# A change to a kernel

A Trainium2 kernel in raw Bass. Each change is traced through the code before it is run; then its result is given, and at the end why.

## The kernel

This version passes the check below. Parts that the changes do not touch are left out, as marked.

~~~python
from contextlib import ExitStack
import concourse.bass as bass
from concourse import mybir
F32 = mybir.dt.float32
F32R = mybir.dt.float32r
BF16 = mybir.dt.bfloat16
I32 = mybir.dt.int32
U32 = mybir.dt.uint32
ALU = mybir.AluOpType
ACT = mybir.ActivationFunctionType
AX = mybir.AxisListType
ds = bass.ds
P = 128
TOP = 2
GT = 7
EPS = 1e-5
SLOPE = 0.01
A_STEPS = 17
B_STEPS = 34
GUESS = float(0x5F3759DF)
AHEAD = 3
XR = 4
RING = 4
N_FOLD = 4
FAR = 1.0e6
def padded_nodes(n):
    return -(-n // (P * GT)) * P * GT
def pieces(n, experts):
    most = (TOP * n + experts * (P - 1)) // P
    least = -(-TOP * n // P)
    tiles = most + most % 2
    return tiles, tiles - least
def back(i, ring=RING):
    return ring if i >= ring else i + GT - max(k for k in range(GT) if k % ring == i)
class Steps:
    def __init__(self, engine, sem, per_group=0):
        self.engine, self.sem, self.per = engine, sem, per_group
        self.base, self.n = 0, 0
    def begin(self, g):
        self.base, self.n = g * self.per, 0
    def end(self):
        assert self.n == self.per, (self.n, self.per)
    def did(self, ins):
        ins.then_inc(self.sem, 1)
        self.n += 1
    def wait(self):
        self.engine.wait_ge(self.sem, self.base + self.n)
def gnn_moe(nc, n, x, edges, gw, attn_l, attn_r, gate_w, gate_b, w1, b1, w2, b2, out):
    D = x.shape[1]
    H, DH = attn_l.shape
    E = gate_w.shape[1]
    HID = w1.shape[2]
    KC = D // P
    HC = HID // P
    NP = padded_nodes(n)
    GROUPS = NP // (P * GT)
    TILES, DUMMIES = pieces(n, E)
    ROW = D + 1 + E
    TOK, CW = D, D + 1
    CAP = NP + P
    XS_ROWS = E * CAP + DUMMIES * P
    assert E == GROUPS + 1
    ZEROS = 16 * (-(-DUMMIES // GT) - (-(1 + DUMMIES) // GT))
    assert out.shape[0] == NP + P * (1 + DUMMIES)
    WIDTH = KC * HID
    assert WIDTH == HC * D
    XW = D + H
    xs = nc.dram_tensor("dispatched_rows", [XS_ROWS, ROW], F32).ap()
    table = nc.dram_tensor("transformed_rows", [NP, XW], F32).ap()
    src_scores = nc.dram_tensor("src_scores", [NP, H], F32).ap()
    with ExitStack() as ctx:
        def sb(name, shape, dt=F32):
            return ctx.enter_context(nc.sbuf_tensor(name, shape, dt))
        def sem(name):
            return ctx.enter_context(nc.semaphore(name))
        bank = [ctx.enter_context(nc.psum_tensor(f"bank{i}", [P, 512], F32)) for i in range(8)]
# ... lines 77 to 85 left out
        tokid = sb("tokid", [P, NP // P], I32)
        far = sb("far", [P, NP // P])
# ... lines 88 to 95 left out
        gatew = sb("gatew", [P, KC, E])
        gateb = sb("gateb", [P, E])
        edge = sb("edge", [P, GROUPS, 2 * GT], I32)
        edge_g = sb("edge_g", [P, 2 * GT], I32)
        turned = sb("turned", [P, RING, D])
        NODES, XTS = GT * D, GT * (D + 2 * H)
        BIASES = max(2 * NODES, NODES + GT * XW)
        shared = sb("shared", [P, max(2 * NODES + 2 * XTS, BIASES + E * HID)])
        xa = [shared[:, k * NODES:(k + 1) * NODES].rearrange("p (t d) -> p t d", t=GT) for k in range(2)]
        xt = [shared[:, 2 * NODES + k * XTS:2 * NODES + (k + 1) * XTS].rearrange("p (t d) -> p t d", t=GT)
              for k in range(2)]
        al = sb("al", [P, GROUPS, GT * H])
        xg = xa[0]
        gx = shared[:, NODES:NODES + GT * XW].rearrange("p (t d) -> p t d", t=GT)
        a_scale = sb("a_scale", [P, 2, GT])
        gal = sb("gal", [P, GT, H])
        attnl, attnr = turned[:, 0, :], turned[:, 1, :]
        rows = sb("rows", [P, GT, ROW])
        st = sb("st", [P, GT, 6])
        ln = [sb(f"ln_{i}", [P, GT]) for i in range(10)]
        sc = sb("sc", [P, GT, H])
        lr = sb("lr", [P, GT, H])
        hm = sb("hm", [P, GT])
        he = sb("he", [P, GT, H])
        hsum = sb("hsum", [P, GT])
        hrec = sb("hrec", [P, GT])
        alpha = sb("alpha", [P, GT, H])
        prod = sb("prod", [P, 2, D])
# ... lines 124 to 132 left out
        erec = sb("erec", [P, GT])
        pr = sb("pr", [P, GT, E])
        pm = sb("pm", [P, GT, E])
        mask = sb("mask", [P, GT, TOP, E])
        both = sb("both", [P, GT, E])
        both16 = sb("both16", [P, GT, E], BF16)
        rank = sb("rank", [P, GT, E])
        mrank = sb("mrank", [P, GT, TOP, E])
        posf = sb("posf", [P, GT, TOP])
        posi = sb("posi", [P, GT, TOP], I32)
        filled = sb("filled", [P, E])
        filled_i = sb("filled_i", [1, E], I32)
        cnt = sb("cnt", [1, E])
        cnt_i = sb("cnt_i", [1, E], I32)
        nt_i = sb("nt_i", [1, E], I32)
        nt = sb("nt", [1, E])
        upto = sb("upto", [1, E])
        TE = TILES * E
        ge = w1s[0:1, 0:TE].rearrange("p (j e) -> p j e", e=E)
        gn = w2s[0:1, 0:TE].rearrange("p (j e) -> p j e", e=E)
        tf = prod[0:1, :, :].rearrange("p s d -> p (s d)")[:, 0:4 * TILES].rearrange("p (k j) -> p k j", k=4)
        ti = sb("ti", [1, 4, TILES], I32)
        hb = shared[:, 0:2 * HID].rearrange("p (s m) -> p s m", s=2)
        b2bc = shared[:, 2 * HID:2 * HID + E * D]
        assert 2 * HID + E * D <= BIASES
        yb = prod
        xin = rows
        xin_flat = rows[:, :, :].rearrange("p s m -> p (s m)")
        b1bc = shared[:, BIASES:BIASES + E * HID]
        xThi = sb("xThi", [P, 2, KC * P], F32R)
        xTlo = sb("xTlo", [P, 2, KC * P], F32R)
        hThi = sb("hThi", [P, 2, HID], F32R)
        hTlo = sb("hTlo", [P, 2, HID], F32R)
        cwring = sb("cwring", [P, TILES])
        toknow = sb("toknow", [P, XR], I32)
# ... lines 168 to 170 left out
        s_settled, s_sp_settled = sem("s_settled"), sem("s_sp_settled")
        a_in, a_store = [sem(f"a_in{i}") for i in range(2)], [sem(f"a_store{i}") for i in range(2)]
        a_rstd, a_turn, a_turned, a_xt, a_out, a_al, a_steps, a_alstore = (
            sem(k) for k in ("a_rstd", "a_turn", "a_turned", "a_xt", "a_out", "a_al", "a_steps", "a_alstore"))
        s_sums, s_centred = sem("s_sums"), sem("s_centred")
        s_gath = [sem(f"s_gath{i}") for i in range(GT)]
        s_scat = [sem(f"s_scat{i}") for i in range(GT)]
        s_edge_g, s_steps, s_b1 = sem("s_edge_g"), sem("s_steps"), sem("s_b1")
        s_harg, s_hexp, s_alpha = sem("s_harg"), sem("s_hexp"), sem("s_alpha")
        s_prod, s_msg, s_x2, s_rstd = sem("s_prod"), sem("s_msg"), sem("s_x2"), sem("s_rstd")
        s_nr, s_t2, s_e2, s_gate = sem("s_nr"), sem("s_t2"), sem("s_e2"), sem("s_gate")
        s_garg, s_gexp, s_both, s_ranks = sem("s_garg"), sem("s_gexp"), sem("s_both"), sem("s_ranks")
        s_pos, s_cw = sem("s_pos"), sem("s_cw")
        s_xin, s_out = sem("s_xin"), sem("s_out")
# ... lines 185 to 191 left out
        LAST = GROUPS - 1
        def tile_rows(dram, g):
            r = g * (GT * P)
            part = dram[r:r + GT * P, :] if isinstance(g, int) else dram[ds(r, GT * P), :]
            return part.rearrange("(p t) c -> p t c", p=P)
        def node_groups(engine, body):
            body(0, 0, 0)
            body(1, 1, 0)
            with engine.Fori(1, GROUPS // 2) as k:
                body(2 * k, 0, k)
                body(2 * k + 1, 1, k)
            body(LAST, 0, LAST // 2)
        def slot_used(g, i, ring=RING):
            return not (isinstance(g, int) and g == 0 and i < ring)
        @block.sync
        def _(sp):
            sp.dma_start(edge[:, :, :], edges).then_inc(s_edge, 16)
            def load_x(g):
                sp.dma_start(xg[:, :, :], tile_rows(x, g)).then_inc(s_xin, 16)
            def load_expert(e):
                a = w1[e:e + 1] if isinstance(e, int) else w1[ds(e, 1)]
                b = w2[e:e + 1] if isinstance(e, int) else w2[ds(e, 1)]
                sp.dma_start(w1s[:, :].rearrange("p (c m) -> p c m", c=KC),
                             a.rearrange("e (c p) m -> p (e c) m", p=P)).then_inc(s_w, 16)
                sp.dma_start(w2s[:, :].rearrange("p (c m) -> p c m", c=HC),
                             b.rearrange("e (c p) m -> p (e c) m", p=P)).then_inc(s_w, 16)
            sp.dma_start(wcat[:, :, 0:D], gw.rearrange("(c p) m -> p c m", p=P)).then_inc(s_vw, 16)
            sp.dma_start(attnl[:, :], attn_l.rearrange("h d -> (h d)").partition_broadcast(P)).then_inc(s_vw, 16)
            sp.dma_start(attnr[:, :], attn_r.rearrange("h d -> (h d)").partition_broadcast(P)).then_inc(s_vw, 16)
            sp.dma_start(xa[0], tile_rows(x, 0)).then_inc(a_in[0], 16)
            sp.dma_start(xa[1], tile_rows(x, 1)).then_inc(a_in[1], 16)
            load_expert(0)
            sp.dma_start(gatew[:, :, :], gate_w.rearrange("(c p) m -> p c m", p=P)).then_inc(s_bias, 16)
            sp.dma_start(gateb[:, :], gate_b.partition_broadcast(P)).then_inc(s_bias, 16)
            def settle():
                sp.sem_inc(s_sp_settled, 1)
            def a_group(g, s, h):
                if not (isinstance(g, int) and g + 2 >= GROUPS):
                    sp.wait_ge(a_turn, GT * (g + 1))
                    settle()
                    sp.wait_ge(a_rstd, g + 1)
                    sp.dma_start(xa[s], tile_rows(x, g + 2)).then_inc(a_in[s], 16)
                sp.wait_ge(a_out, GT * (g + 1))
                sp.dma_start(tile_rows(table, g), xt[s][:, :, 0:XW]).then_inc(a_store[s], 16)
            a_group(0, 0, 0)
            a_group(1, 1, 0)
# ... lines 238 to 240 left out
            for g in range(GROUPS - GROUPS % 2 - 2, GROUPS):
                a_group(g, g % 2, g // 2)
            sp.wait_ge(a_al, GROUPS)
            sp.dma_start(src_scores.rearrange("(g p t) h -> p g (t h)", g=GROUPS, p=P), al[:, :, :]
                         ).then_inc(a_alstore, 16)
            load_x(0)
            def group(g, last):
                if isinstance(g, int) and g == 0:
                    for s in range(2):
                        sp.wait_ge(a_store[s], 16 * ((GROUPS + 1 - s) // 2))
                    sp.dma_start(b1bc, b1.rearrange("e m -> (e m)").partition_broadcast(P)).then_inc(s_b1, 16)
                sp.wait_ge(s_wlo, 2 * (g + 1))
                load_expert(g + 1)
                sp.wait_ge(s_x2, GT * (g + 1))
                sp.dma_start(tile_rows(out, g), xg[:, :, :]).then_inc(s_out, 16)
                if not last:
                    sp.wait_ge(s_out, 16 * (g + 1))
                    settle()
                    sp.wait_ge(s_nr, GT * (g + 1))
                    sp.wait_ge(s_t2, GT * (g + 1))
                    load_x(g + 1)
            group(0, False)
            with sp.Fori(1, LAST) as g:
                group(g, False)
            group(LAST, True)
            sp.wait_ge(s_out, 16 * GROUPS)
            sp.wait_ge(s_tables, 1)
            sp.dma_start(b2bc, b2.rearrange("e m -> (e m)").partition_broadcast(P)).then_inc(s_b1, 16)
            sp.wait_ge(s_pool, 1)
            for e in range(E):
                r = sp.value_load(filled_i[0:1, e:e + 1], min_val=e * CAP, max_val=e * CAP + NP)
                sp.dma_start(xs[ds(r, P), :], padrow[:, :]).then_inc(s_pads, 16)
            sp.wait_ge(s_pads, 16 * E)
            sp.wait_ge(s_zero, ZEROS)
            for i in range(GT):
                sp.wait_ge(s_scat[i], 32 * GROUPS)
            def load_tile(j, s):
                if not (isinstance(j, int) and j < XR):
                    sp.wait_ge(p_xT, j - XR + 1)
                    sp.wait_ge(p_cw, j - XR + 1)
                    sp.wait_ge(p_tok, j - XR + 1)
                r = sp.value_load(ti[0:1, 1, ds(j, 1)], min_val=0, max_val=XS_ROWS - P)
                sp.dma_start(xin[:, s, :], xs[ds(r, P), :]).then_inc(p_xin[s], 16)
            for j in range(XR):
                load_tile(j, j)
# ... lines 286 to 291 left out
        def _(pool):
            pool.memset(rows[:, :, :], 0.0).then_inc(s_const, 1)
            pool.memset(padrow[:, :], 0.0).then_inc(s_const, 1)
            pool.memset(ident[:, :], 0.0).then_inc(s_const, 1)
# ... lines 296 to 298 left out
            pool.memset(one8[:, :], 1.0).then_inc(s_const, 1)
            pool.iota(tokid[:, :], [[P * GT, GROUPS], [1, GT]], base=0, channel_multiplier=GT).then_inc(s_const, 1)
            pool.memset(keep[:, :], 1.0).then_inc(s_const, 1)
            pool.memset(far[:, :], 0.0).then_inc(s_const, 1)
            pool.iota(iota_e[:, :], [[1, E]], base=0, channel_multiplier=0,
                      allow_small_or_imprecise_dtypes=True).then_inc(s_const, 1)
            pool.iota(region0[:, :], [[CAP, E]], base=0, channel_multiplier=0,
                      allow_small_or_imprecise_dtypes=True).then_inc(s_const, 1)
            pool.iota(filled[:, :], [[CAP, E]], base=0, channel_multiplier=0,
                      allow_small_or_imprecise_dtypes=True).then_inc(s_const, 1)
            pool.iota(iota_j[:, :], [[1, TILES]], base=0, channel_multiplier=0,
                      allow_small_or_imprecise_dtypes=True).then_inc(s_const, 1)
            pool.wait_ge(s_const, 14)
            pool.affine_select(ident[:, :], ident[:, :], [[1, P]], ALU.not_equal, 1.0, base=0,
# ... lines 313 to 319 left out
            pool.iota(rows[:, :, TOK:TOK + 1].bitcast(I32), [[P, GT], [1, 1]], base=NP,
                      channel_multiplier=1).then_inc(s_const, 1)
            pool.iota(padrow[:, TOK:TOK + 1].bitcast(I32), [[1, 1]], base=NP, channel_multiplier=1).then_inc(s_pool, 1)
            pool.wait_ge(s_edge, 16)
            def settle():
                pool.sem_inc(s_settled, 1)
            def gathers(g, first):
                if not first:
                    for i in range(GT):
                        pool.wait_ge(s_gath[i], 32 * g)
                at = edge[:, g, :] if isinstance(g, int) else edge[:, ds(g, 1), :].rearrange("p a t -> p (a t)")
                pool.tensor_copy(edge_g[:, :], at).then_inc(s_edge_g, 1)
                pool.wait_ge(s_edge_g, g + 1)
                for i in range(GT):
                    if not first:
                        pool.wait_ge(s_prod, GT * (g - 1) + i + 1)
                    settle()
                    pool.indirect_dma_start(gx[:, i, :], None, table,
                                            bass.IndirectOffsetOnAxis(edge_g[:, i:i + 1], 0)).then_inc(s_gath[i], 16)
                    pool.indirect_dma_start(gal[:, i, :], None, src_scores,
                                            bass.IndirectOffsetOnAxis(edge_g[:, GT + i:GT + i + 1], 0)
                                            ).then_inc(s_gath[i], 16)
            def scatters(g):
                pool.wait_ge(s_nr, GT * (g + 1))
                settle()
                pool.wait_ge(s_pos, g + 1)
                settle()
                for i in range(GT):
                    for k in range(TOP):
                        pool.indirect_dma_start(xs, bass.IndirectOffsetOnAxis(posi[:, i, k:k + 1], 0), rows[:, i, :],
                                                None, bounds_check=XS_ROWS - 1, oob_is_err=False
                                                ).then_inc(s_scat[i], 16)
            pool.wait_ge(s_const, 19)
            for t0 in range(0, DUMMIES, GT):
                m = min(GT, DUMMIES - t0)
                pool.dma_start(xs[E * CAP + t0 * P:E * CAP + (t0 + m) * P, :].rearrange("(t p) c -> p t c", p=P),
                               rows[:, 0:m, :]).then_inc(s_zero, 16)
            for t0 in range(0, 1 + DUMMIES, GT):
                m = min(GT, 1 + DUMMIES - t0)
                pool.dma_start(out[NP + t0 * P:NP + (t0 + m) * P, :].rearrange("(t p) c -> p t c", p=P),
                               rows[:, 0:m, 0:D]).then_inc(s_zero, 16)
            def set_apart(g, s, h):
                pool.wait_ge(a_out, GT * (g + 1))
                pool.tensor_copy(al[:, g, :].rearrange("p (t h) -> p t h", t=GT) if isinstance(g, int)
                                 else al[:, ds(g, 1), :].rearrange("p a (t h) -> p (a t) h", t=GT),
                                 xt[s][:, :, XW:XW + H]).then_inc(a_al, 1)
            node_groups(pool, set_apart)
            for s in range(2):
                pool.wait_ge(a_store[s], 16 * ((GROUPS + 1 - s) // 2))
            pool.wait_ge(a_alstore, 16)
            gathers(0, True)
            gathers(1, False)
            scatters(0)
            with pool.Fori(1, LAST) as g:
                gathers(g + 1, False)
                scatters(g)
            scatters(LAST)
            pool.wait_ge(s_tables, 1)
            pool.wait_ge(s_out, 16 * GROUPS)
            pool.wait_ge(s_zero, ZEROS)
            def half(j):
                return j // 2 if isinstance(j, int) else j >> 1
            def keep_tokens(j, i):
                n_load = j // XR + 1 if isinstance(j, int) else (j >> 2) + 1
                pool.wait_ge(p_xin[i], 16 * n_load)
                settle()
                pool.tensor_copy(toknow[:, i:i + 1], xin[:, i, TOK:TOK + 1].bitcast(I32)).then_inc(p_tok, 1)
            def add_tile(j, i, ahead=True):
                s = i % 2
                first = isinstance(j, int) and j < 2
# ... lines 390 to 404 left out
                pool.indirect_dma_start(out, bass.IndirectOffsetOnAxis(toknow[:, i:i + 1], 0), yb[:, s, :], None,
                                        compute_op=ALU.add).then_inc(p_add[s], 16)
            keep_tokens(0, 0)
            keep_tokens(1, 1)
# ... lines 409 to 418 left out
        def _(act):
            def split_high(e):
                act.wait_ge(s_w, 32 * (e + 1))
                act.activation(w1hi[:, ds(e * (KC * HID), KC * HID)], w1s[:, :], ACT.Copy).then_inc(s_whi, 1)
                act.activation(w2hi[:, ds(e * (HC * D), HC * D)], w2s[:, :], ACT.Copy).then_inc(s_whi, 1)
            def a_group(g, s, h):
                if isinstance(g, int) and g == 1:
                    split_high(0)
                def turned_out(i):
                    n_tile = GT * g + i + 1
                    act.wait_ge(a_turn, n_tile)
                    if slot_used(g, i):
                        act.wait_ge(a_xt, n_tile - back(i))
                    act.activation(turned[:, i % RING, :], bank[i % RING][:, 0:D], ACT.Copy).then_inc(a_turned, 1)
                def product_out(i):
                    act.wait_ge(a_xt, GT * g + i + 1)
                    if i == 0:
                        act.wait_ge(a_rstd, g + 1)
                    act.activation(xt[s][:, i, :], bank[RING + i % RING][:, 0:D + 2 * H], ACT.Copy,
                                   scale=a_scale[:, s, i:i + 1]).then_inc(a_out, 1)
                for i in range(GT):
                    turned_out(i)
                    if i == 1 and not (isinstance(g, int) and g < 2):
                        act.wait_ge(a_store[s], 16 * h)
                        act.wait_ge(a_al, g - 1)
                    if i:
                        product_out(i - 1)
                product_out(GT - 1)
            node_groups(act, a_group)
            def group(g):
                first = isinstance(g, int) and g == 0
                act.wait_ge(s_harg, g + 1)
                act.activation(he[:, :, :], he[:, :, :], ACT.Exp).then_inc(s_hexp, 1)
                act.wait_ge(s_alpha, g + 1)
                def weigh_heads(i):
                    if slot_used(g, i, 2):
                        act.wait_ge(s_msg, GT * g + i + 1 - back(i, 2))
                    for k in range(H):
                        at = slice(k * DH, (k + 1) * DH)
                        ins = act.activation(prod[:, i % 2, at], gx[:, i, at], ACT.Copy, scale=alpha[:, i, k:k + 1])
                    ins.then_inc(s_prod, 1)
                def turned_out(i):
                    act.wait_ge(s_t2, GT * g + i + 1)
                    if slot_used(g, i):
                        act.wait_ge(s_gate, GT * g + i + 1 - back(i))
                    act.activation(turned[:, i % RING, :], bank[i % RING][:, 0:D], ACT.Copy).then_inc(s_e2, 1)
                LAG = 3
                for i in range(GT + LAG):
                    if i < GT:
                        weigh_heads(i)
                    if i >= LAG:
                        turned_out(i - LAG)
                split_high(g + 1)
                act.wait_ge(s_rstd, g + 1)
                if first:
                    act.wait_ge(s_zero, ZEROS)
                for i in range(GT):
                    if not first:
                        act.wait_ge(s_scat[i], 32 * g)
                    act.activation(rows[:, i, 0:D], xg[:, i, :], ACT.Identity, bias=ln[8][:, i:i + 1],
                                   scale=ln[6][:, i:i + 1]).then_inc(s_nr, 1)
                act.wait_ge(s_garg, g + 1)
                act.activation(ex[:, :, :], em[:, :, :], ACT.Exp).then_inc(s_gexp, 1)
            group(0)
            with act.Fori(1, GROUPS) as g:
                group(g)
            def half(j):
                return j // 2 if isinstance(j, int) else j >> 1
            def x_high(j, s):
                act.wait_ge(p_xT, j + 1)
                if not isinstance(j, int) or j >= 2:
                    act.wait_ge(p_h, j - 1)
                act.activation(xThi[:, s, :], bank[0][:, 0:D], ACT.Copy).then_inc(p_xhi, 1)
            def gelu(j, s):
                act.wait_ge(p_bias, j + 1)
                act.activation(hb[:, s, :], hb[:, s, :], ACT.Gelu).then_inc(p_gelu, 1)
            def h_high(j, s):
                act.wait_ge(p_hT, j + 1)
                if not isinstance(j, int) or j >= 2:
                    act.wait_ge(p_y, j - 1)
                act.activation(hThi[:, s, :], bank[3 + s][:, :], ACT.Copy).then_inc(p_hhi, 1)
            def y_out(j, s):
                act.wait_ge(p_yb, j + 1)
                act.activation(yb[:, s, :], yb[:, s, :], ACT.Copy, scale=cwring[:, ds(j, 1)]).then_inc(p_yout, 1)
            x_high(0, 0)
            gelu(0, 0)
            x_high(1, 1)
            def step(j, s):
                if not (isinstance(j, int) and j + 1 >= TILES):
                    x_high(j + 1, 1 - s)
                gelu(j, s)
                h_high(j - 1, 1 - s)
                if not isinstance(j, int) or j >= 2:
                    y_out(j - 2, s)
# ... lines 513 to 524 left out
        def _(dve):
            def split_low(e, which):
                at = ds(e * (KC * HID), KC * HID)
                hi, lo, stage = ((w1hi, w1lo, w1s), (w2hi, w2lo, w2s))[which]
                dve.wait_ge(s_whi, 2 * e + 1 + which)
                dve.tensor_tensor(lo[:, at], stage[:, :], hi[:, at].bitcast(F32), ALU.subtract).then_inc(s_wlo, 1)
            dve.wait_ge(s_vw, 48)
            fold = Steps(dve, s_fold)
# ... lines 533 to 539 left out
            FOLDS = fold.n
# ... lines 541 to 543 left out
            for c in range(KC):
                dve.scalar_tensor_tensor(wcat[:, c, :], bank[7][:, 0:D + 2 * H], -1.0 / D, wcat[:, c, :], ALU.mult,
                                         ALU.add).then_inc(s_centred, 1)
                dve.scalar_tensor_tensor(gatew[:, c, :], bank[6][:, 0:E], -1.0 / D, gatew[:, c, :], ALU.mult,
                                         ALU.add).then_inc(s_centred, 1)
            def variance(t):
                msum, md, vs, mean, md2, vs2, veps = (ln[k][:, :] for k in (0, 1, 2, 3, 4, 9, 5))
                dve.tensor_tensor(vs, st[:, :, 2], st[:, :, 5], ALU.add)
                t.did(dve.tensor_tensor(md, st[:, :, 1], st[:, :, 4], ALU.subtract))
                dve.tensor_tensor(msum, st[:, :, 1], st[:, :, 4], ALU.add)
                t.wait()
                t.did(dve.tensor_tensor(md2, md, md, ALU.mult))
                t.did(dve.tensor_scalar(vs2, vs, 1.0 / D, EPS, ALU.mult, ALU.add))
                t.wait()
                t.did(dve.scalar_tensor_tensor(veps, md2, 0.25, vs2, ALU.mult, ALU.add))
                t.did(dve.tensor_scalar(mean, msum, 0.5, None, ALU.mult))
                t.wait()
            def rstd(t, result, free=None):
                minus_half, square, part_, veps, guess, r = (ln[k] for k in (1, 2, 4, 5, 6, 7))
                t.did(dve.tensor_scalar(guess[:, :].bitcast(I32), veps[:, :].bitcast(I32), 1, None,
# ... lines 564 to 589 left out
                def free():
                    if not (isinstance(g, int) and g < 2):
                        dve.wait_ge(a_out, GT * (g - 1))
                rstd(ta, a_scale[:, s, :], free)
                dve.sem_inc(a_rstd, 1)
                ta.end()
                if isinstance(g, int) and g == 1:
                    split_low(0, 0)
                    split_low(0, 1)
            node_groups(dve, a_group)
            t = Steps(dve, s_steps, B_STEPS)
            def group(g):
                first = isinstance(g, int) and g == 0
                t.begin(g)
                for i in range(GT):
                    dve.wait_ge(s_gath[i], 32 * (g + 1))
                t.did(dve.tensor_tensor(sc[:, :, :], gx[:, :, D:XW], gal[:, :, :], ALU.add))
                t.wait()
                t.did(dve.scalar_tensor_tensor(lr[:, :, :], sc[:, :, :], SLOPE, sc[:, :, :], ALU.mult, ALU.max))
                t.wait()
                t.did(dve.tensor_reduce(hm[:, :], lr[:, :, :], AX.X, ALU.max))
                t.wait()
                dve.tensor_tensor(he[:, :, :], lr[:, :, :], hm[:, :].unsqueeze(2).to_broadcast([P, GT, H]),
# ... lines 613 to 621 left out
                def heads(i):
                    dve.wait_ge(s_prod, GT * g + i + 1)
                    dve.tensor_reduce(msg[:, i % RING, :], prod[:, i % 2, :].rearrange("p (h d) -> p d h", h=H),
                                      AX.X, ALU.add).then_inc(s_msg, 1)
                def residual(i):
                    dve.wait_ge(s_msg, GT * g + i + 1)
                    xv = xg[:, i, :].rearrange("p (h d) -> p h d", h=H)
                    dve.tensor_tensor(xv, xv, msg[:, i % RING, :].unsqueeze(1).to_broadcast([P, H, DH]), ALU.add
                                      ).then_inc(s_x2, 1)
# ... lines 631 to 674 left out
                dve.wait_ge(s_gexp, g + 1)
                dve.tensor_tensor(pr[:, :, :], ex[:, :, :], both[:, :, :], ALU.mult)
                t.did(dve.tensor_reduce(esum[:, :], ex[:, :, :], AX.X, ALU.add))
                t.wait()
                t.did(dve.reciprocal(erec[:, :], esum[:, :]))
                t.wait()
                if first:
                    dve.wait_ge(s_zero, ZEROS)
                else:
                    for i in range(GT):
                        dve.wait_ge(s_scat[i], 32 * g)
                dve.tensor_copy(rows[:, 0:GT, TOK].bitcast(I32), tokid[:, at])
                dve.tensor_tensor(rows[:, 0:GT, CW:ROW], pr[:, :, :], erec[:, :].unsqueeze(2).to_broadcast([P, GT, E]),
                                  ALU.mult).then_inc(s_cw, 1)
                dve.wait_ge(s_ranks, g + 1)
                t.did(dve.tensor_tensor(rank[:, :, :], bank[6][:, 0:GT * E].rearrange("p (t e) -> p t e", e=E),
                                        filled[:, :].unsqueeze(1).to_broadcast([P, GT, E]), ALU.add))
                t.wait()
                dve.tensor_tensor(filled[:, :], bank[6][:, 64:64 + E], filled[:, :], ALU.add)
                t.did(dve.tensor_tensor(mrank[:, :, :, :], mask[:, :, :, :],
                                        rank[:, :, :].unsqueeze(2).to_broadcast([P, GT, TOP, E]), ALU.mult))
                t.wait()
                t.did(dve.tensor_reduce(posf[:, :, :], mrank[:, :, :, :], AX.X, ALU.add))
                t.wait()
                dve.tensor_tensor(posi[:, :, :], posf[:, :, :], far[:, at].unsqueeze(2).to_broadcast([P, GT, TOP]),
                                  ALU.add).then_inc(s_pos, 1)
                t.end()
            group(0)
            with dve.Fori(1, GROUPS) as g:
                group(g)
            u = Steps(dve, s_tab)
            dve.wait_ge(s_wlo, 2 * E)
            dve.tensor_copy(filled_i[:, :], filled[0:1, :])
            u.did(dve.tensor_tensor(cnt[:, :], filled[0:1, :], region0[0:1, :], ALU.subtract))
            u.wait()
            u.did(dve.tensor_scalar(cnt_i[:, :], cnt[:, :], float(P - 1), None, ALU.add))
# ... lines 711 to 733 left out
            dve.scalar_tensor_tensor(ti[:, 3, 0:TILES - AHEAD], ti[:, 0, AHEAD:], float(E), ti[:, 0, 0:TILES - AHEAD],
                                     ALU.mult, ALU.add)
            dve.tensor_scalar(ti[:, 2, :], tf[:, 1, :], 2.0, None, ALU.max).then_inc(s_tables, 1)
            def expert(j):
                return dve.value_load(ti[0:1, 0, ds(j, 1)], min_val=0, max_val=E - 1)
            def add_bias1(j, s, e):
                dve.wait_ge(p_h, j + 1)
                if not isinstance(j, int) or j >= 2:
                    dve.wait_ge(p_hT, j - 1)
                dve.tensor_tensor(hb[:, s, :], bank[1 + s][:, :], b1bc[:, ds(e * HID, HID)],
                                  ALU.add).then_inc(p_bias, 1)
                slot = j % XR if isinstance(j, int) else j & (XR - 1)
                dve.tensor_copy(cwring[:, ds(j, 1)], xin_flat[:, ds(slot * ROW + CW + e, 1)]).then_inc(p_cw, 1)
            def add_bias2(j, s, e, first):
                dve.wait_ge(p_y, j + 1)
                if not first:
                    dve.wait_ge(p_add[s], 16 * half(j))
                dve.tensor_tensor(yb[:, s, :], bank[5 + s][:, 0:D], b2bc[:, ds(e * D, D)], ALU.add).then_inc(p_yb, 1)
            def x_low(j, s):
                dve.wait_ge(p_xhi, j + 1)
                dve.tensor_tensor(xTlo[:, s, :], bank[0][:, 0:D], xThi[:, s, :].bitcast(F32),
                                  ALU.subtract).then_inc(p_xlo, 1)
            def h_low(j, s):
                dve.wait_ge(p_hhi, j + 1)
                dve.tensor_tensor(hTlo[:, s, :], bank[3 + s][:, :], hThi[:, s, :].bitcast(F32),
                                  ALU.subtract).then_inc(p_hlo, 1)
            def half(j):
                return j // 2 if isinstance(j, int) else j >> 1
            dve.wait_ge(s_b1, 32)
            x_low(0, 0)
            add_bias1(0, 0, expert(0))
            x_low(1, 1)
            def step(j, s, e, load_next=True):
                add_bias1(j, s, e)
                start = isinstance(j, int) and j < 2
                e_back = None if start else expert(j - 2)
                if not (isinstance(j, int) and j + 1 >= TILES):
                    x_low(j + 1, 1 - s)
                if not start:
                    add_bias2(j - 2, s, e_back, isinstance(j, int) and j < 4)
                e_next = expert(j + 1) if load_next else None
                h_low(j - 1, 1 - s)
                return e_next
# ... lines 777 to 790 left out
        def _(pe):
# ... lines 792 to 794 left out
            def transpose_pair(to, src):
                for c in range(KC):
                    ins = pe.transpose(to[:, c * P:(c + 1) * P], src[:, c * P:(c + 1) * P], ident[:, :])
                return ins
            for c in range(KC):
                pe.matmul(bank[7][:, 0:D + 2 * H], ones32[:, :], wcat[:, c, :], start=c == 0, stop=c == KC - 1)
            for c in range(KC):
                ins = pe.matmul(bank[6][:, 0:E], ones32[:, :], gatew[:, c, :], start=c == 0, stop=c == KC - 1)
            ins.then_inc(s_sums, 1)
            def a_group(g, s, h):
                def product(i):
                    pe.wait_ge(a_turned, GT * g + i + 1)
                    if isinstance(g, int) and g == 0 and i == 0:
                        pe.wait_ge(s_centred, 2 * KC)
                    if slot_used(g, i):
                        pe.wait_ge(a_out, GT * g + i + 1 - back(i))
                    for c in range(KC):
                        ins = pe.matmul(bank[RING + i % RING][:, 0:D + 2 * H], turned[:, i % RING, c * P:(c + 1) * P],
                                        wcat[:, c, :], start=c == 0, stop=c == KC - 1)
                    ins.then_inc(a_xt, 1)
                for i in range(GT):
                    if i == 0:
# ... lines 817 to 824 left out
            def gate(g, i):
                pe.wait_ge(s_e2, GT * g + i + 1)
                for c in range(KC):
                    ins = pe.matmul(bank[5][:, i * E:(i + 1) * E], turned[:, i % RING, c * P:(c + 1) * P],
                                    gatew[:, c, :], start=c == 0, stop=c == KC - 1)
                ins.then_inc(s_gate, 1)
            def group(g):
                for i in range(GT):
                    pe.wait_ge(s_x2, GT * g + i + 1)
                    if slot_used(g, i):
                        pe.wait_ge(s_e2, GT * g + i + 1 - back(i))
                    transpose_pair(bank[i % RING], xg[:, i, :]).then_inc(s_t2, 1)
                    if i:
                        gate(g, i - 1)
                gate(g, GT - 1)
                pe.wait_ge(s_both, g + 1)
                r = bank[6][:, 0:GT * E].rearrange("p (t e) -> p t e", e=E)
                pe.matmul(r, upper[:, :], both16[:, :, :], start=True, stop=False)
                for i in range(GT - 1):
                    m = GT - 1 - i
                    pe.matmul(r[:, i + 1:GT, :], ones[:, :], both16[:, i:i + 1, :].to_broadcast([P, m, E]),
                              start=False, stop=i == GT - 2)
                for i in range(GT):
                    ins = pe.matmul(bank[6][:, 64:64 + E], ones[:, :], both16[:, i, :], start=i == 0, stop=i == GT - 1)
                ins.then_inc(s_ranks, 1)
            group(0)
            with pe.Fori(1, GROUPS) as g:
                group(g)
            def half(j):
                return j // 2 if isinstance(j, int) else j >> 1
            def turn_x(j, i):
                n_load = j // XR + 1 if isinstance(j, int) else (j >> 2) + 1
                pe.wait_ge(p_xin[i], 16 * n_load)
                if not isinstance(j, int) or j >= 1:
                    pe.wait_ge(p_xlo, j)
                transpose_pair(bank[0], xin[:, i, 0:D]).then_inc(p_xT, 1)
            def weights(of, base, start, width):
                return of[:, start:start + (E - 1) * WIDTH + width][:, ds(base, width)]
            def first_product(j, s, base, between=None):
                pe.wait_ge(p_xhi, j + 1)
                o = bank[1 + s][:, :]
# ... lines 866 to 871 left out
                for c in range(KC):
                    ins = pe.matmul(o, xTlo[:, s, c * P:(c + 1) * P], weights(w1hi, base, c * HID, HID), start=False,
                                    stop=c == KC - 1)
                ins.then_inc(p_h, 1)
                return result
            def turn_h(j, s):
                pe.wait_ge(p_gelu, j + 1)
                for c in range(HC):
                    ins = pe.transpose(bank[3 + s][:, c * P:(c + 1) * P], hb[:, s, c * P:(c + 1) * P], ident[:, :])
                ins.then_inc(p_hT, 1)
            def second_product(j, s, base):
                pe.wait_ge(p_hhi, j + 1)
# ... lines 884 to 891 left out
                for c in range(HC):
                    ins = pe.matmul(o, hTlo[:, s, c * P:(c + 1) * P], weights(w2hi, base, c * D, D), start=False,
                                    stop=c == HC - 1)
                ins.then_inc(p_y, 1)
            def places(j):
                pair = pe.value_load(ti[0:1, 3, ds(j, 1)], min_val=0, max_val=E * E - 1)
                return (pair & (E - 1)) * WIDTH, ((pair >> (E.bit_length() - 1)) & (E - 1)) * WIDTH
            def place(j):
                return places(j)[0]
# ... lines 901 to 907 left out
            def step(j, i, now, end=False):
                s = i % 2
                on = not isinstance(j, int)
                here, ahead = now
                if on or j + AHEAD < TILES:
                    turn_x(j + AHEAD, (i + AHEAD) % XR)
                second_product(j, s, here)
                if on or j + 1 < TILES:
                    turn_h(j + 1, 1 - s)
                if on or j + AHEAD < TILES:
                    return first_product(j + AHEAD, 1 - s, ahead, None if end else lambda: places(j + 1))
                return places(j + 1) if j + 1 < TILES else None
# ... lines 920 to 930 left out
def kernel(x, src, dst, L0_gnn_weight, L0_gnn_attn_l, L0_gnn_attn_r, L0_ffn_gate_w, L0_ffn_gate_b, L0_ffn_W1,
# ... lines 932 to 939 left out
    def by_tile(index):
        a = np.pad(np.asarray(index)[:n], (0, pad)).reshape(-1, P, GT)
        return a.transpose(1, 0, 2)
# ... lines 943 to 956 left out
    args = [nc.dram_tensor(k, a.shape, mybir.dt.from_np(a.dtype), kind="ExternalInput").ap()
            for k, a in arrays.items()]
    rows = n + pad + P * (1 + pieces(n, experts)[1])
    out = nc.dram_tensor("out", (rows, x.shape[1]), F32, kind="ExternalOutput").ap()
# ... lines 961 to 964 left out
~~~

## The check

Each version is built for the chip and then run in the instruction-level simulator with its race detector on. The run must end, and the outputs must be finite and agree with the reference within bounds. A version can fail by a data race, a semaphore race, a deadlock, NaN or inf, wrong values, a read of memory that it has not written, or a refusal by the build. The simulator fills memory that was never written with NaN and refuses most reads of bytes that still belong to an earlier tile. The race detector takes semaphore waits and drains, with what follows from them, as order. Queue order serves between TensorE's matmuls and transposes, except in the row-tile case below; on another engine it does not order a compute instruction's write after an earlier compute instruction's read, whatever the distance. It also counts as data races, when nothing orders them, two engines on one PSUM bank and 32-partition quadrant, reads included; two matmuls from different row tiles of one tiling mode into one bank and quadrant; and two Pool instructions in which different Q7 cores both read or both write the same 16 partitions, the cores being counted from each operand's start partition. A wait on an engine's compute instruction covers its earlier compute instructions. Most reads of SBUF or PSUM bytes last written under another tensor's name are refused, padding included.

## Change 1, to the kernel above

~~~diff
--- before.py
+++ after.py
@@ -59,6 +59,7 @@
     TOK, CW = D, D + 1
     CAP = NP + P
     XS_ROWS = E * CAP + DUMMIES * P
+    assert GROUPS % 2 == 1 and GROUPS >= 5
     assert E == GROUPS + 1
     ZEROS = 16 * (-(-DUMMIES // GT) - (-(1 + DUMMIES) // GT))
     assert out.shape[0] == NP + P * (1 + DUMMIES)
@@ -99,18 +100,21 @@
         edge_g = sb("edge_g", [P, 2 * GT], I32)
         turned = sb("turned", [P, RING, D])
         NODES, XTS = GT * D, GT * (D + 2 * H)
-        BIASES = max(2 * NODES, NODES + GT * XW)
-        shared = sb("shared", [P, max(2 * NODES + 2 * XTS, BIASES + E * HID)])
+        shared = sb("shared", [P, max(2 * NODES + 2 * XTS, NODES + 2 * GT * XW + GT * ROW,
+                                      2 * HID + E * (D + HID))])
         xa = [shared[:, k * NODES:(k + 1) * NODES].rearrange("p (t d) -> p t d", t=GT) for k in range(2)]
         xt = [shared[:, 2 * NODES + k * XTS:2 * NODES + (k + 1) * XTS].rearrange("p (t d) -> p t d", t=GT)
               for k in range(2)]
         al = sb("al", [P, GROUPS, GT * H])
         xg = xa[0]
-        gx = shared[:, NODES:NODES + GT * XW].rearrange("p (t d) -> p t d", t=GT)
+        gx = [shared[:, NODES + k * GT * XW:NODES + (k + 1) * GT * XW].rearrange("p (t d) -> p t d", t=GT)
+              for k in range(2)]
         a_scale = sb("a_scale", [P, 2, GT])
-        gal = sb("gal", [P, GT, H])
+        gal = sb("gal", [P, 2, GT, H])
         attnl, attnr = turned[:, 0, :], turned[:, 1, :]
         rows = sb("rows", [P, GT, ROW])
+        R1 = NODES + 2 * GT * XW
+        out_rows = [rows, shared[:, R1:R1 + GT * ROW].rearrange("p (t d) -> p t d", t=GT)]
         st = sb("st", [P, GT, 6])
         ln = [sb(f"ln_{i}", [P, GT]) for i in range(10)]
         sc = sb("sc", [P, GT, H])
@@ -139,7 +143,7 @@
         rank = sb("rank", [P, GT, E])
         mrank = sb("mrank", [P, GT, TOP, E])
         posf = sb("posf", [P, GT, TOP])
-        posi = sb("posi", [P, GT, TOP], I32)
+        posi = sb("posi", [P, 2, GT, TOP], I32)
         filled = sb("filled", [P, E])
         filled_i = sb("filled_i", [1, E], I32)
         cnt = sb("cnt", [1, E])
@@ -154,11 +158,10 @@
         ti = sb("ti", [1, 4, TILES], I32)
         hb = shared[:, 0:2 * HID].rearrange("p (s m) -> p s m", s=2)
         b2bc = shared[:, 2 * HID:2 * HID + E * D]
-        assert 2 * HID + E * D <= BIASES
+        b1bc = shared[:, 2 * HID + E * D:2 * HID + E * (D + HID)]
         yb = prod
         xin = rows
         xin_flat = rows[:, :, :].rearrange("p s m -> p (s m)")
-        b1bc = shared[:, BIASES:BIASES + E * HID]
         xThi = sb("xThi", [P, 2, KC * P], F32R)
         xTlo = sb("xTlo", [P, 2, KC * P], F32R)
         hThi = sb("hThi", [P, 2, HID], F32R)
@@ -174,7 +177,7 @@
             sem(k) for k in ("a_rstd", "a_turn", "a_turned", "a_xt", "a_out", "a_al", "a_steps", "a_alstore"))
         s_sums, s_centred = sem("s_sums"), sem("s_centred")
         s_gath = [sem(f"s_gath{i}") for i in range(GT)]
-        s_scat = [sem(f"s_scat{i}") for i in range(GT)]
+        s_scat = [[sem(f"s_scat{s}_{i}") for i in range(GT)] for s in range(2)]
         s_edge_g, s_steps, s_b1 = sem("s_edge_g"), sem("s_steps"), sem("s_b1")
         s_harg, s_hexp, s_alpha = sem("s_harg"), sem("s_hexp"), sem("s_alpha")
         s_prod, s_msg, s_x2, s_rstd = sem("s_prod"), sem("s_msg"), sem("s_x2"), sem("s_rstd")
@@ -245,10 +248,6 @@
                          ).then_inc(a_alstore, 16)
             load_x(0)
             def group(g, last):
-                if isinstance(g, int) and g == 0:
-                    for s in range(2):
-                        sp.wait_ge(a_store[s], 16 * ((GROUPS + 1 - s) // 2))
-                    sp.dma_start(b1bc, b1.rearrange("e m -> (e m)").partition_broadcast(P)).then_inc(s_b1, 16)
                 sp.wait_ge(s_wlo, 2 * (g + 1))
                 load_expert(g + 1)
                 sp.wait_ge(s_x2, GT * (g + 1))
@@ -263,9 +262,13 @@
             with sp.Fori(1, LAST) as g:
                 group(g, False)
             group(LAST, True)
+            sp.wait_ge(s_prod, GT * GROUPS)
+            for i in range(GT):
+                sp.wait_ge(s_scat[1][i], 32 * (GROUPS // 2))
+            sp.dma_start(b1bc, b1.rearrange("e m -> (e m)").partition_broadcast(P)).then_inc(s_b1, 16)
             sp.wait_ge(s_out, 16 * GROUPS)
+            sp.dma_start(b2bc, b2.rearrange("e m -> (e m)").partition_broadcast(P)).then_inc(s_b1, 16)
             sp.wait_ge(s_tables, 1)
-            sp.dma_start(b2bc, b2.rearrange("e m -> (e m)").partition_broadcast(P)).then_inc(s_b1, 16)
             sp.wait_ge(s_pool, 1)
             for e in range(E):
                 r = sp.value_load(filled_i[0:1, e:e + 1], min_val=e * CAP, max_val=e * CAP + NP)
@@ -273,7 +276,7 @@
             sp.wait_ge(s_pads, 16 * E)
             sp.wait_ge(s_zero, ZEROS)
             for i in range(GT):
-                sp.wait_ge(s_scat[i], 32 * GROUPS)
+                sp.wait_ge(s_scat[0][i], 32 * ((GROUPS + 1) // 2))
             def load_tile(j, s):
                 if not (isinstance(j, int) and j < XR):
                     sp.wait_ge(p_xT, j - XR + 1)
@@ -323,32 +326,32 @@
             pool.wait_ge(s_edge, 16)
             def settle():
                 pool.sem_inc(s_settled, 1)
-            def gathers(g, first):
-                if not first:
+            def gathers(g, s):
+                if not isinstance(g, int) or g > 0:
                     for i in range(GT):
                         pool.wait_ge(s_gath[i], 32 * g)
                 at = edge[:, g, :] if isinstance(g, int) else edge[:, ds(g, 1), :].rearrange("p a t -> p (a t)")
                 pool.tensor_copy(edge_g[:, :], at).then_inc(s_edge_g, 1)
                 pool.wait_ge(s_edge_g, g + 1)
                 for i in range(GT):
-                    if not first:
-                        pool.wait_ge(s_prod, GT * (g - 1) + i + 1)
+                    if not isinstance(g, int) or g > 1:
+                        pool.wait_ge(s_prod, GT * (g - 2) + i + 1)
                     settle()
-                    pool.indirect_dma_start(gx[:, i, :], None, table,
+                    pool.indirect_dma_start(gx[s][:, i, :], None, table,
                                             bass.IndirectOffsetOnAxis(edge_g[:, i:i + 1], 0)).then_inc(s_gath[i], 16)
-                    pool.indirect_dma_start(gal[:, i, :], None, src_scores,
+                    pool.indirect_dma_start(gal[:, s, i, :], None, src_scores,
                                             bass.IndirectOffsetOnAxis(edge_g[:, GT + i:GT + i + 1], 0)
                                             ).then_inc(s_gath[i], 16)
-            def scatters(g):
+            def scatters(g, s):
                 pool.wait_ge(s_nr, GT * (g + 1))
                 settle()
                 pool.wait_ge(s_pos, g + 1)
                 settle()
                 for i in range(GT):
                     for k in range(TOP):
-                        pool.indirect_dma_start(xs, bass.IndirectOffsetOnAxis(posi[:, i, k:k + 1], 0), rows[:, i, :],
-                                                None, bounds_check=XS_ROWS - 1, oob_is_err=False
-                                                ).then_inc(s_scat[i], 16)
+                        pool.indirect_dma_start(xs, bass.IndirectOffsetOnAxis(posi[:, s, i, k:k + 1], 0),
+                                                out_rows[s][:, i, :], None, bounds_check=XS_ROWS - 1, oob_is_err=False
+                                                ).then_inc(s_scat[s][i], 16)
             pool.wait_ge(s_const, 19)
             for t0 in range(0, DUMMIES, GT):
                 m = min(GT, DUMMIES - t0)
@@ -367,13 +370,15 @@
             for s in range(2):
                 pool.wait_ge(a_store[s], 16 * ((GROUPS + 1 - s) // 2))
             pool.wait_ge(a_alstore, 16)
-            gathers(0, True)
-            gathers(1, False)
-            scatters(0)
-            with pool.Fori(1, LAST) as g:
-                gathers(g + 1, False)
-                scatters(g)
-            scatters(LAST)
+            for g in range(3):
+                gathers(g, g % 2)
+            with pool.Fori(0, (GROUPS - 3) // 2) as k:
+                scatters(2 * k, 0)
+                gathers(2 * k + 3, 1)
+                scatters(2 * k + 1, 1)
+                gathers(2 * k + 4, 0)
+            for g in range(GROUPS - 3, GROUPS):
+                scatters(g, g % 2)
             pool.wait_ge(s_tables, 1)
             pool.wait_ge(s_out, 16 * GROUPS)
             pool.wait_ge(s_zero, ZEROS)
@@ -445,8 +450,7 @@
                         product_out(i - 1)
                 product_out(GT - 1)
             node_groups(act, a_group)
-            def group(g):
-                first = isinstance(g, int) and g == 0
+            def group(g, s, h):
                 act.wait_ge(s_harg, g + 1)
                 act.activation(he[:, :, :], he[:, :, :], ACT.Exp).then_inc(s_hexp, 1)
                 act.wait_ge(s_alpha, g + 1)
@@ -455,7 +459,7 @@
                         act.wait_ge(s_msg, GT * g + i + 1 - back(i, 2))
                     for k in range(H):
                         at = slice(k * DH, (k + 1) * DH)
-                        ins = act.activation(prod[:, i % 2, at], gx[:, i, at], ACT.Copy, scale=alpha[:, i, k:k + 1])
+                        ins = act.activation(prod[:, i % 2, at], gx[s][:, i, at], ACT.Copy, scale=alpha[:, i, k:k + 1])
                     ins.then_inc(s_prod, 1)
                 def turned_out(i):
                     act.wait_ge(s_t2, GT * g + i + 1)
@@ -470,18 +474,16 @@
                         turned_out(i - LAG)
                 split_high(g + 1)
                 act.wait_ge(s_rstd, g + 1)
-                if first:
+                if isinstance(g, int) and g == 0:
                     act.wait_ge(s_zero, ZEROS)
                 for i in range(GT):
-                    if not first:
-                        act.wait_ge(s_scat[i], 32 * g)
-                    act.activation(rows[:, i, 0:D], xg[:, i, :], ACT.Identity, bias=ln[8][:, i:i + 1],
+                    if not isinstance(g, int) or g > 1:
+                        act.wait_ge(s_scat[s][i], 32 * h)
+                    act.activation(out_rows[s][:, i, 0:D], xg[:, i, :], ACT.Identity, bias=ln[8][:, i:i + 1],
                                    scale=ln[6][:, i:i + 1]).then_inc(s_nr, 1)
                 act.wait_ge(s_garg, g + 1)
                 act.activation(ex[:, :, :], em[:, :, :], ACT.Exp).then_inc(s_gexp, 1)
-            group(0)
-            with act.Fori(1, GROUPS) as g:
-                group(g)
+            node_groups(act, group)
             def half(j):
                 return j // 2 if isinstance(j, int) else j >> 1
             def x_high(j, s):
@@ -598,12 +600,11 @@
                     split_low(0, 1)
             node_groups(dve, a_group)
             t = Steps(dve, s_steps, B_STEPS)
-            def group(g):
-                first = isinstance(g, int) and g == 0
+            def group(g, s, h):
                 t.begin(g)
                 for i in range(GT):
                     dve.wait_ge(s_gath[i], 32 * (g + 1))
-                t.did(dve.tensor_tensor(sc[:, :, :], gx[:, :, D:XW], gal[:, :, :], ALU.add))
+                t.did(dve.tensor_tensor(sc[:, :, :], gx[s][:, :, D:XW], gal[:, s, :, :], ALU.add))
                 t.wait()
                 t.did(dve.scalar_tensor_tensor(lr[:, :, :], sc[:, :, :], SLOPE, sc[:, :, :], ALU.mult, ALU.max))
                 t.wait()
@@ -678,13 +679,13 @@
                 t.wait()
                 t.did(dve.reciprocal(erec[:, :], esum[:, :]))
                 t.wait()
-                if first:
+                if isinstance(g, int) and g == 0:
                     dve.wait_ge(s_zero, ZEROS)
-                else:
+                if not isinstance(g, int) or g > 1:
                     for i in range(GT):
-                        dve.wait_ge(s_scat[i], 32 * g)
-                dve.tensor_copy(rows[:, 0:GT, TOK].bitcast(I32), tokid[:, at])
-                dve.tensor_tensor(rows[:, 0:GT, CW:ROW], pr[:, :, :], erec[:, :].unsqueeze(2).to_broadcast([P, GT, E]),
+                        dve.wait_ge(s_scat[s][i], 32 * h)
+                dve.tensor_copy(out_rows[s][:, 0:GT, TOK].bitcast(I32), tokid[:, at])
+                dve.tensor_tensor(out_rows[s][:, 0:GT, CW:ROW], pr[:, :, :], erec[:, :].unsqueeze(2).to_broadcast([P, GT, E]),
                                   ALU.mult).then_inc(s_cw, 1)
                 dve.wait_ge(s_ranks, g + 1)
                 t.did(dve.tensor_tensor(rank[:, :, :], bank[6][:, 0:GT * E].rearrange("p (t e) -> p t e", e=E),
@@ -696,12 +697,10 @@
                 t.wait()
                 t.did(dve.tensor_reduce(posf[:, :, :], mrank[:, :, :, :], AX.X, ALU.add))
                 t.wait()
-                dve.tensor_tensor(posi[:, :, :], posf[:, :, :], far[:, at].unsqueeze(2).to_broadcast([P, GT, TOP]),
+                dve.tensor_tensor(posi[:, s, :, :], posf[:, :, :], far[:, at].unsqueeze(2).to_broadcast([P, GT, TOP]),
                                   ALU.add).then_inc(s_pos, 1)
                 t.end()
-            group(0)
-            with dve.Fori(1, GROUPS) as g:
-                group(g)
+            node_groups(dve, group)
             u = Steps(dve, s_tab)
             dve.wait_ge(s_wlo, 2 * E)
             dve.tensor_copy(filled_i[:, :], filled[0:1, :])
~~~

### Trace

1. Diff hunks in order.
 - Constants: new assert that GROUPS is odd and at least 5.
 - `shared`: resized, `BIASES` gone; `gx` becomes two slots, `gal` gains a slot dimension, and `out_rows` pairs `rows` with a slice of `shared` at R1.
 - `posi`: gains a slot dimension.
 - `b1bc`: moves directly behind `b2bc`; the old assert goes.
 - `s_scat`: split by parity, 2 x GT semaphores.
 - SP `group`: loses the b1 load and its `a_store` waits.
 - SP after the groups: waits on `s_prod` and `s_scat[1]`, then the b1 load; then `s_out`, then the b2 load, now ahead of `s_tables`.
 - SP: the final scatter wait covers only `s_scat[0]`.
 - Pool: `gathers(g, s)` waits on `s_prod` two groups back; `scatters(g, s)` uses slots; gathers run up to three groups ahead.
 - ACT `group` and DVE `group`: slots s and counts h, driven by `node_groups`.

2. Sizes. `hThi` of width HID is filled from `bank[3 + s][:, :]`, so HID = 512. `(E - 1)` is a mask, so E is a power of two. `bank[6][:, 0:GT * E]` must end by column 64, so E is at most 8. GROUPS = E - 1 is at least 5, so E = 8 and GROUPS = 7. n exceeds 5376, so TILES is at least 91. `tf` needs 4*TILES = 364 or more within 2*D, so D is at least 256 (D = 128 is excluded); `transpose_pair` suggests D = 256. Then NODES = 1792 and ROW = 265. H is not printed; H = 4 serves as an example: XW = 260, XTS = 1848.

3. Layout in fp32 columns of `shared`, H = 4:
 - xg = xa[0]: 0..1792
 - xa[1]: 1792..3584
 - xt[0]: 3584..5432
 - xt[1]: 5432..7280
 - gx[0]: 1792..3612
 - gx[1]: 3612..5432
 - out_rows[1]: 5432..7287
 - hb: 0..1024
 - b2bc: 1024..3072
 - b1bc: 3072..7168
 The size goes from 7708 to 7287 columns, so space is no concern. All are views of one tensor name.

4. Does gx[1] land on xt[0] while phase A still uses it? Pool waits on both `a_store` counts and on `a_alstore`, which SP issued after `a_al` reached GROUPS. The first gather follows these, so both the table stores and the Pool copies of xt are done.

5. Is out_rows[1] written before xt[1] is free? ACT writes it in group 1 after `s_harg` 2, which DVE raises after `s_gath`, which follows those Pool waits. Its first scatter reads columns 0..D (ACT), TOK (DVE) and CW..ROW (DVE), which is all 265 columns, so no byte is unwritten. `s_nr` and `s_pos` order both writers; DVE raises `s_pos` after the `s_cw` instruction.

6. Gather slots. gathers(2) into gx[0] waits for `s_prod` at i+1, so ACT has read tile i of group 0; DVE's read of the scores precedes `s_alpha`, which ACT awaited. A middle trip, gathers(5), waits for 7*3+i+1, group 3. The last, gathers(6), waits for group 4. `edge_g` is rewritten only after every `s_gath[i]` reaches 32*g, so its earlier DMAs are finished, and no two groups' counts mix on one semaphore.

7. Pool order: gathers 0, 1, 2; k = 0: scatters 0, gathers 3, scatters 1, gathers 4; k = 1: scatters 2, gathers 5, scatters 3, gathers 6; then scatters 4, 5, 6. Could it lock? gathers(3) needs ACT group 1's heads, and ACT and DVE groups 0 and 1 wait for no scatter. ACT group 2 needs scatter 0, already issued. From the printed waits no cycle appears.

8. Parity counts. `node_groups` gives (2,0,1), (3,1,1), (4,0,2), (5,1,2), (6,0,3). Group 2 waits for 32 (scatter 0); group 6 waits for 96 (scatters 0, 2, 4). Scatter g+2 follows `s_nr`, which follows scatter g's full count, so no partial counts mix. `posi[:, s]` is rewritten after the same DVE waits. At the end SP has `s_scat[1]` at 96 and `s_scat[0]` at 128, covering all seven groups before `xs` is read and `rows` reused.

9. `first` is gone from DVE's `group`; whether lines 613 to 621 or 631 to 674 use it is not visible, and nothing rests on that.

10. b1 load into 3072..7168. The latest occupants are gx and out_rows[1]. `s_prod` at 49 covers ACT's gx reads and, through `s_alpha`, DVE's; `s_scat[1]` at 96 covers the odd scatters. Ordered on every count.

11. b2 load into 1024..3072. These columns include 1024..1792 of xg, which are tiles 4, 5 and 6. Who reads those in group 6, apart from DVE?
 - SP's store to `out`: covered by `s_out` at 112.
 - PE `transpose_pair(bank[i % RING], xg[:, i, :])`, raising `s_t2`.
 - ACT `act.activation(out_rows[s][:, i, 0:D], xg[:, i, :], ...)`, raising `s_nr`.
 In `group(LAST, True)` the waits on `s_nr` and `s_t2` sit under `if not last:` and are skipped.

12. Do SP's remaining waits imply those reads? `s_x2` at 49 is raised by DVE `residual`, before PE's transpose of tile 6, which itself waits for 49. `s_prod` at 49 is raised by `weigh_heads(6)`, issued on ACT before the normalising activations. `s_scat[1]` at 96 ends with group 5. `s_wlo` at 14 concerns expert 6, converted on ACT in group 5. `s_out` follows only the store's own read. None reaches group 6's normalising activations or its last transpose.

13. Previously `s_tables` stood in front of this DMA. DVE raises it after group 6, which waits for `s_gexp`, raised by ACT after every normalising activation, and for `s_ranks`, raised by PE after its transposes. That wait now comes one line after the b2 load, so the path is gone. The DMA issued on SP may overwrite xg tiles 4 to 6 while ACT, still due to run `split_high(7)` and wait for `s_rstd`, has yet to read them. No wait the other way exists either: none of ACT's or PE's group-6 waits concerns `s_b1`.

14. Weighing. Slots, counts and the b1 move close. The b2 load has no order against the group-6 reads of xg by ACT (and PE); this is missing on every schedule, whatever the timing. Wrong values could also follow, but the unordered pair is met first. The forecast is a data race on `shared`, columns 1024..1792.

Verdict before the run: it fails with a data race (chance of passing: 4 in 100).

### Result

The version failed with a data race.

~~~text
RaceCondition: Single-core race (core 0)
WRITE(shared) without proper synchronization with prior op READ(shared) which is Activation instruction #419, but this WRITE is only synchronized with Activation instructions through #408. The current op is SDMA packets on HWDGE queue of SP (qSPDynamicHW) engines 0,1,2,3,4,5,6,7,8,9,10,11,12,13,14,15 (#52 on engine 0).
Prior Instruction I-2273 : ACT Activation wait:S[s_scat0_4]>=96 out=[dt.float32@rows_set+1060:[[1855, 128], [1, 256]]] in=[dt.float32@shared_set+1024:[[7287, 128], [1, 256]], dt.float32@ln_8_set+4:[[7, 128], [1, 1]], dt.float32@ln_6_set+4:[[7, 128], [1, 1]], 0] func=ActivationFunctionType.Identity  update:S[s_nr]++1
Current Instruction I-172 :  SP DMACopy wait:S[s_out]>=112 out=[dt.float32@shared_set+1024:[[7287, 128], [1, 2048]]] in=[dt.float32@b2_set:[[0, 128], [1, 2048]]] queue=qSPDynamicHW mode=Copy oob_is_err=True cce_op=AluOpType.bypass single_packet=False ant_dge_precooked=True  update:S[s_b1]+=16
~~~

## Trying a fix

Steps 11 to 13 found this. The WRITE is `I-172`, the b2 load, waiting on `s_out` 112. The READ is `I-2273`, group 6's normalising activation of tile 4, at byte offset 1024 of `rows`. The load needs `s_tables` in front, which also covers PE's `xg` reads.

~~~diff
--- before.py
+++ after.py
@@ -268,6 +268,6 @@
             sp.dma_start(b1bc, b1.rearrange("e m -> (e m)").partition_broadcast(P)).then_inc(s_b1, 16)
             sp.wait_ge(s_out, 16 * GROUPS)
+            sp.wait_ge(s_tables, 1)
             sp.dma_start(b2bc, b2.rearrange("e m -> (e m)").partition_broadcast(P)).then_inc(s_b1, 16)
-            sp.wait_ge(s_tables, 1)
             sp.wait_ge(s_pool, 1)
             for e in range(E):
~~~

`s_tables` follows DVE's group-6 waits on `s_gexp` and `s_ranks`, so ACT's normalising reads and PE's transposes precede the b2 load. No deadlock arises, because DVE raises `s_tables` before it waits for `s_b1` at 32. The early b1 load stays and touches no column of `xg`. The remaining risk is a second fault hidden behind this race, in the new slots or in left-out lines; the printed counts close, so a pass is likely. Chance of passing: 91 in 100.

The patched version passed the check.

The pass shows that moving the b2 load back behind `s_tables` cures the fault, though not on a chip, where the patched version was not run. It gives up the early b2 load and waits for DVE's tables, more than the `xg` reads need. "The load needs `s_tables` in front" is therefore too strong: by the printed lines, waits for `s_nr` and `s_t2` at 49 would cover the ACT and PE reads. The cause misplaces the read, "at byte offset 1024 of `rows`": the message reads `shared_set+1024`, element 1024 of `shared`; `rows` is its output. No run tested the early b1 load alone.

## Why change 1 failed

The check's rule decides: only semaphore waits, drains and what follows from them order a DMA's write after another engine's read. Before the change, `sp.wait_ge(s_tables, 1)` stood in front of the b2 load and protected these columns. A chip could be harmed: the Trainium skill's architecture page says that engines synchronise only through semaphores, so biases could replace `xg` before ACT reads it (not run).

The trace in hindsight. The trace's forecast was right, by the true cause. Steps 11 to 13 decided it: the overlap with tiles 4 to 6, the `s_nr` and `s_t2` waits skipped under `if not last:`, and the `s_tables` wait that now comes too late. The message confirms D = 256, guessed in step 2, the 7287 columns of step 3, and group 6's wait for 96 on `s_scat[0]` in step 8. Step 9 is wrong that nothing rests on the unseen lines: a use of the removed `first` there would have stopped the build. Both versions built and ran, so that did not happen. The patched version keeps the slots, the parity counts and the b1 move, which settles the doubts of steps 4 to 8 and 10 for the check. Step 12's unordered PE transposes are the same fault, closed there through `s_ranks`, which DVE awaits before it raises `s_tables`.

To carry over. When a load into an aliased buffer moves ahead of a wait, list every last reader of the old bytes and find a remaining wait that each reader's own increment, or for a compute instruction that of a later compute instruction on its engine, satisfies, directly or through a chain of waits on other engines, as `s_tables` does here. Waits skipped in the last trip of a loop need the same check.
